# A change to a kernel

A Trainium2 kernel in Tile. Each change is traced through the code before it is run; then its result is given, and at the end why.

## The inputs

From the reference program:

~~~python
kernel_name = 'mk_cond_seq_d1_seqx_r2_4bd396'
~~~

The reference program's inputs, by name, type and shape:

~~~text
x: float32 [8, 1024, 512]
cond_1024: float32 [8, 512]
L0_cond_Wqkv: float32 [512, 1536]
L0_cond_Wproj: float32 [512, 512]
L0_cond_bproj: float32 [512]
L0_cond_W1: float32 [512, 2048]
L0_cond_b1: float32 [2048]
L0_cond_W2: float32 [2048, 512]
L0_cond_b2: float32 [512]
L0_cond_g1: float32 [512]
L0_cond_be1: float32 [512]
L0_cond_g2: float32 [512]
L0_cond_be2: float32 [512]
L0_cond_Wada: float32 [512, 3072]
L0_cond_bada: float32 [3072]
~~~

## The kernel

This version passes the check below. Parts that the changes do not touch are left out, as marked.

~~~python
from contextlib import ExitStack
import concourse.bass as bass
import concourse.tile as tile
from concourse import mybir
from concourse.bass import ts
from concourse.masks import make_causal_mask, make_identity
from concourse._compat import with_exitstack
F32 = mybir.dt.float32
BF16 = mybir.dt.bfloat16
AF = mybir.ActivationFunctionType
ALU = mybir.AluOpType
AX = mybir.AxisListType
# ... lines 13 to 36 left out
):
    nc = tc.nc
    B, T, D = x.shape
    HD = W1.shape[1]
    P = 128
    hd = D // H
    scale = float(hd) ** -0.5
    TB = 512
    NTT = TB // P
    NHALF = T // TB
    NC = D // P
# ... lines 48 to 50 left out
    NQ = HD // D
    HB = D // 2
# ... lines 53 to 57 left out
    xrp = ctx.enter_context(tc.tile_pool(name="xrp", bufs=2))
    pp = ctx.enter_context(tc.tile_pool(name="pp", bufs=1))
    rowp = ctx.enter_context(tc.tile_pool(name="rowp", bufs=1))
    tmp = ctx.enter_context(tc.tile_pool(name="tmp", bufs=2))
    small = ctx.enter_context(tc.tile_pool(name="small", bufs=2))
    kept = ctx.enter_context(tc.tile_pool(name="kept", bufs=1, space=bass.MemoryType.DRAM))
    ps_st = ctx.enter_context(tc.tile_pool(name="ps_st", bufs=1, space=PSUM))
    ps_po = ctx.enter_context(tc.tile_pool(name="ps_po", bufs=1, space=PSUM))
    ps_l = ctx.enter_context(tc.tile_pool(name="ps_l", bufs=1, space=PSUM))
    ctx.enter_context(tc.manual_schedule())
    blocks = [(b, h) for b in range(B) for h in range(NHALF)]
    NB = len(blocks)
    now = {"PE": 0.0, "DVE": 0.0, "ACT": 0.0, "POOL": 0.0, "SP": 0.0, "DMA": 0.0}
    written, left = {}, {}
    shape = [None]
    pool_spans = []
    NEVER = float("inf")
# ... lines 75 to 79 left out
    def due(reads=(), writes=()):
        t = 0.0
        for k in reads:
            t = max(t, written.get(k, 0.0))
        for k in writes:
            t = max(t, left.get(k, 0.0))
        return t
    def note(engine, ns, reads=(), writes=(), port=False):
        start = max(now[engine], due(reads, writes))
        if port:
            start = max([start] + [b for a, b in pool_spans if a <= start < b])
        end = start + ns
        now[engine] = end
        if engine == "POOL":
            pool_spans.append((start, end))
            del pool_spans[:-16]
        for k in reads:
            left[k] = max(left.get(k, 0.0), end + SYNC)
        for k in writes:
            written[k] = end + SYNC
        return end
    def note_dma(ns, reads=(), writes=(), after=0.0):
        begun = max(now["SP"], due(reads, ()), after)
        now["SP"] = begun + ISSUE
        now["DMA"] = max(begun + BEGIN, now["DMA"]) + ns
        for k in writes:
            written[k] = now["DMA"] + LAND
    def note_pe(ns, form, reads=(), writes=()):
        now["PE"] = max(now["PE"], due(reads, writes))
# ... lines 109 to 111 left out
        note("PE", ns, reads)
# ... lines 113 to 115 left out
    def note_act(ns, func, reads=(), writes=()):
        if func is not None and table[0] != func:
            table[0] = func
            ns += TABLE
        note("ACT", ns, reads, writes)
    def sooner(reads, writes, dve, act):
        t = due(reads, writes)
        return "DVE" if max(now["DVE"], t) + dve <= max(now["ACT"], t) + act else "ACT"
    margin = [1500]
    def either(out, a, b, op, reads, writes):
        n = 1
        for d in out.shape[1:]:
            n *= d
        on_dve, on_pool = 60 + 1.24 * n, 120 + 2.28 * n
        t = due(reads, writes)
        if max(now["DVE"], t) + on_dve + margin[0] < max(now["POOL"], t) + on_pool:
            nc.vector.tensor_tensor(out, a, b, op)
            note("DVE", on_dve, reads, writes, port=True)
        else:
            nc.gpsimd.tensor_tensor(out, a, b, op)
            note("POOL", on_pool, reads, writes)
    banks = [ps_l.tile([P, TB], F32, tag=f"l{i}", name=f"bank_{i}") for i in range(3)]
    live = [False] * len(banks)
    BANK = "a bank"
    def bank_at():
        free = [left.get(("l", i), 0.0) for i in range(3) if not live[i]]
        return min(free, default=NEVER)
    def lin_bank():
        i = min(
            (i for i in range(3) if not live[i]),
            key=lambda i: left.get(("l", i), 0.0),
        )
        live[i] = True
        return i
    def copy_out(dst, bank, src, writes=(), last=True):
        key = ("l", bank)
        if sooner([key], writes, 690, 585) == "DVE":
            nc.vector.tensor_copy(dst, src)
            note("DVE", 690, [key], writes)
        else:
            nc.scalar.copy(dst, src)
            note_act(585, None, [key], writes)
        live[bank] = not last
    def combine_out(out, bank, src, other, reads=(), writes=(), op=ALU.add, last=True):
        ready = due([("l", bank)], writes)
        if op is ALU.add and out is not other and max(now["DVE"], ready) > max(now["ACT"], ready) + 3500:
            nc.scalar.copy(out, src)
            note_act(585, None, [("l", bank)], writes)
            either(out, out, other, op, [*reads, *writes], writes)
        else:
            nc.vector.tensor_tensor(out, src, other, op)
            note("DVE", 690, [("l", bank), *reads], writes)
        live[bank] = not last
    def matmul(ps, lhsT, rhs, start, stop, reads=(), bank=None):
        for j in range(HPG):
            r = slice(j * hd, (j + 1) * hd)
            columns = lhsT[:, r] if len(lhsT.shape) == 2 else lhsT[:, j, :]
            nc.tensor.matmul(
                ps[r, :], columns, rhs, start=start, stop=stop, skip_group_check=True
# ... lines 175 to 178 left out
        note_pe(2 * COLUMN * n, "columns", reads, [] if bank is None else [("l", bank)])
    MM = 853
# ... lines 181 to 184 left out
    def quarter(w, i, kh, fh):
        r0, f0 = kh * HB, i * D + fh * HB
        if w is W2:
            r0, f0 = kh * (HD // 2) + i * HB, fh * HB
        return w[r0 : r0 + HB, f0 : f0 + HB].rearrange("(k p) n -> p k n", p=P)
    def mlp_steps(n):
        return [("u", n, i) for i in range(NQ)] + [("d", n, part) for part in range(4)]
    plan = {
        -1: [("mod", 0), ("mod", 1), ("sums", "k", 0), ("norm_columns_a",), ("at", 0)]
        + [("load_xa", 1), ("sums", "q", 0), ("k", 0), ("norm_a", 1), ("q", 0)]
        + [("sums", "v", 0), ("at", 1), ("v", 0)],
# ... lines 196 to 199 left out
    for w in range(1, NB):
        n = w - 1
        m = mlp_steps(n)
        even = blocks[n][1] == 0
        rows_a = [("rows", blocks[n][0], "a")] if even else []
        rows_m = [("rows", blocks[n][0], "m")] if even else []
        own = m[:1] + ([("load_xa", w + 2)] if w + 2 < NB else []) + m[1:3]
        own += [("norm_a", w + 2)] if w + 2 < NB else []
        if w == NB - 1:
            steps = late[:2] + rows_a + [("proj", n), ("mt", n)] + late[2:]
            steps += rows_m + own + m[3:5] + [("load_xr", w)]
            late = m[5:]
        else:
            steps = late + [("v", w)] + rows_a + [("proj", n), ("mt", n), ("k", w + 1)]
            if w > 3 and blocks[w][1]:
                steps = late[:-1] + rows_a + [("proj", n), ("mt", n)] + late[-1:] + [("k", w + 1)]
            if w == 2:
                steps = late + [("v", w), ("k", w + 1)] + rows_a + [("proj", n), ("mt", n)]
            if w == 1:
                steps = rows_a + [("k", w + 1), ("proj", n), ("mt", n)]
            early_v = [("v", w + 1)] if w > 2 and not blocks[w][1] else []
            steps += early_v + [("q", w + 1)] + rows_m + own
            at = [("at", w + 2)] if w + 2 < NB else []
            if blocks[w][1] == 0:
                steps += m[3:5] + [("load_xr", w)]
                late = m[5:6] + at + m[6:]
            else:
                steps += m[3:5] + [("load_xr", w)] + m[5:6] + at
                late = m[6:]
        plan[w] = steps
    n = NB - 1
# ... lines 231 to 240 stand in the diff
    AT = {"A11": (0, 0), "A12": (1, 0), "A22": (1, 1)}
    FULL = {"A11": (0, 0), "A12": (1, 0), "A21": (0, 1), "A22": (1, 1)}
    RAW = ((0, 0), (1, 0), (0, 1), (1, 1))
    GATES = {"a": (2, bproj), "m": (5, b2)}
    def raw_step(step):
        return step[0] in ("k", "q", "v") and step[1] == 0
    def pieces_of(step):
        kind = step[0]
        if kind == "mod":
            return [(Wada, step[1], kh, fh) for kh, fh in RAW]
        if kind == "gates":
# ... lines 252 to 258 stand in the diff
                (W2, i, *AT[a]) if a in AT else (W2, i, a)
                for a in DOWN_ORDER[step[2]]
                for i in range(NQ)
            ]
        if kind == "sums":
# ... lines 264 to 277 stand in the diff
    ring, used, taken = [], set(), [0]
    freed = {}
    def fetch():
        while len(ring) < len(order) and (len(ring) < RING or len(ring) - RING in used):
            i = len(ring)
            at = order[i]
            is_sum = isinstance(at[2], str)
            if is_sum and (id(at[0]), *at[1:]) not in kept_sums:
                return
            w = wp.tile([P, D], F32, tag="w", name=f"w_{i}")
            note_dma(680, [], [("w", i)], freed.get(i - RING, 0.0) + 300)
            if len(at) == 4:
                nc.sync.dma_start(w.rearrange("p (k n) -> p k n", n=HB), quarter(*at))
            elif is_sum:
                nc.sync.dma_start(w, kept_sums[id(at[0]), at[1], at[2]])
            else:
                nc.sync.dma_start(w, rows_of(*at))
            ring.append(w)
# ... lines 296 to 303 left out
    def release(*indices):
        used.update(indices)
# ... lines 306 to 308 left out
    def halves(i):
        return piece(i).rearrange("p (k n) -> p k n", n=HB)
    cond_sb = tmp.tile([P, TB], F32, tag="y", name="cond_sb")[:B, :]
    nc.sync.dma_start(cond_sb, cond)
    vecs = [(g1, NC), (be1, NC), (g2, NC), (be2, NC), (bproj, NC), (b2, NC), (b1, NF), (bada, NMOD)]
    n_rows = sum(n for _, n in vecs)
    rows = tmp.tile([P, TB], F32, tag="y", name="rows")[:n_rows, :P]
    at, r0 = [], 0
    for v, n in vecs:
        nc.scalar.dma_start(rows[r0 : r0 + n, :], v.rearrange("(c p) -> c p", p=P))
        at.append(r0)
        r0 += n
    O_G1, O_BE1, O_G2, O_BE2, O_BPROJ, O_B2, O_B1, O_BADA = at
    by_pe = {"a0", "a1", "m0", "m1", f"m{NB - 2}", f"m{NB - 1}"}
    Q = P // NTT
    def hat_tile(key):
        return tmp.tile([P, NTT, D], F32, tag="hat", name=f"hat_{key}", bufs=1)
    def load_x(n):
        b, h = blocks[n]
        rows = hat_tile(f"a{n}")
        written["hat free"] = NEVER
        for t in range(NTT):
# ... lines 331 to 335 left out
            note_dma(3600, [], [("x", f"a{n}")])
# ... lines 337 to 355 left out
    cond_act = tmp.tile([P, TB], F32, tag="top", name="cond_act", bufs=1)[:B, :]
# ... lines 357 to 370 left out
    def modulation(i):
        at = take(4)
# ... lines 373 to 375 left out
        part = {kf: halves(j) for kf, j in zip(RAW, at)}
        yield [("w", i) for i in at], [BANK]
        bank = lin_bank()
        pm = banks[bank][:, : NC * B].rearrange("p (c b) -> p c b", b=B)
        for c in range(NC):
            for k in range(NC):
                w = part[k // 2, c // 2][:, k % 2, ts(c % 2, P)]
                matmul(pm[:, c, :], w, condT[:, k, :], k == 0, k == NC - 1, [("w", i) for i in at], bank)
                note("PE", 90)
                yield [], []
        release(*at)
        combine_out(
# ... lines 388 to 390 left out
            cols[:, O_BADA + i * NC : O_BADA + (i + 1) * NC].unsqueeze(2).to_broadcast([P, NC, B]),
        )
    def half(i, size):
        return slice(i * size, (i + 1) * size)
    def spread(o):
        return cols[:, o : o + NC].unsqueeze(2).to_broadcast([P, NC, B])
    def norm_columns(name, shift_at, gain_at, o_g, o_b):
# ... lines 398 to 401 left out
        nc.vector.tensor_tensor(gain, one_plus, spread(o_g), ALU.mult)
        nc.vector.tensor_tensor(shift, one_plus, spread(o_b), ALU.mult)
# ... lines 404 to 406 left out
    gate_rows = {}
    kept_rows = {}
    def gates(kind):
        i, bias = GATES[kind]
        at = take(4)
# ... lines 412 to 414 left out
        part = {kf: halves(j) for kf, j in zip(RAW, at)}
        b_gate = tmp.tile([P, D], F32, tag="y", name=f"b_gate_{kind}")[:B, :]
        b_out = tmp.tile([P, D], F32, tag="y", name=f"b_out_{kind}")[:B, :]
        nc.sync.dma_start(b_gate, bada[i * D : (i + 1) * D].unsqueeze(0).to_broadcast([B, D]))
        nc.sync.dma_start(b_out, bias.unsqueeze(0).to_broadcast([B, D]))
        note_dma(200)
        note_dma(200)
        yield [("w", i) for i in at], [BANK]
        bank = lin_bank()
        ps = banks[bank][:B, :]
        for fh in range(2):
            for k in range(NC):
                if fh + k:
                    yield [], []
                nc.tensor.matmul(
                    ps[:, half(fh, HB)], condT[:, k, :], part[k // 2, fh][:, k % 2, :],
                    start=fh + k == 0, stop=k == NC - 1, skip_group_check=True,
                )
                note_pe(2 * COLUMN * HB, "columns", [], [("l", bank)])
        release(*at)
        combine_out(b_gate, bank, ps, b_gate)
        nc.vector.tensor_tensor(b_out, b_out, b_gate, ALU.mult)
        note("DVE", 700, [], [("gate", kind)], port=True)
        for name, row in ((f"g{kind}", b_gate), (f"gb{kind}", b_out)):
            kept_rows[name] = kept.tile([B, D], F32, tag=f"kept_{name}", name=f"kept_{name}")
            nc.sync.dma_start(kept_rows[name], row)
            note_dma(200, [("gate", kind)])
    def gate_broadcasts(b, kind):
        name = f"g{kind}"
        row = rowp.tile([P, D], F32, tag=f"row{name}", name=f"row_{name}_{b}")
        nc.sync.dma_start(row, kept_rows[name][b : b + 1, :].to_broadcast([P, D]))
        gate_rows[name] = row
        note_dma(900, [], [("row", name)])
    def bias_row(n, kind):
        b = blocks[n][0]
        row = rowp.tile([P, D], F32, tag="rowgb", name=f"row_gb{kind}_{n}")
        nc.sync.dma_start(row, kept_rows[f"gb{kind}"][b : b + 1, :].to_broadcast([P, D]))
        gate_rows[f"gb{kind}"] = row
        note_dma(900, ["rowgb free"], [("row", f"gb{kind}", n)])
    jobs = []
    def add_job(job, reads, first=False):
        at = sum(1 for other in jobs if other[2]) if first else len(jobs)
        jobs.insert(at, (job, reads, first))
    def run_jobs(everything=False):
        while jobs and (
            everything or (now["DVE"] <= now["PE"] and due(jobs[0][1]) <= now["PE"])
        ):
            jobs.pop(0)[0]()
    act_jobs = []
    def run_act_jobs(everything=False):
        while act_jobs and (
            everything or (min(now["ACT"], now["DVE"]) <= now["PE"] + 1500 and due(act_jobs[0][1]) <= now["PE"])
        ):
            act_jobs.pop(0)[0]()
    pool_jobs = []
    def run_pool_jobs(everything=False):
        while pool_jobs and (
            everything or (now["POOL"] <= now["PE"] and due(pool_jobs[0][1]) <= now["PE"])
        ):
            pool_jobs.pop(0)[0]()
    excursions = []
    alone = [True]
    def excursion(job, reads, first=False):
# ... lines 478 to 481 left out
    def run_excursions(limit=None):
        n = len(excursions) if limit is None else min(limit, len(excursions))
        for _ in range(n):
            excursions.pop(0)[0]()
    def hurry():
        while jobs and due(jobs[0][1]) <= now["PE"] + 500:
            jobs.pop(0)[0]()
        while act_jobs and due(act_jobs[0][1]) <= now["PE"] + 500:
            act_jobs.pop(0)[0]()
        while excursions and due(excursions[0][1]) <= now["PE"] + 500:
            excursions.pop(0)[0]()
    hats = {}
    def normalize(tiles, key, sources):
        for t in range(NTT):
            written["hat", key, t] = NEVER
        free = ["hat free"] if key[0] == "m" else []
# ... lines 498 to 500 left out
        def statistics(t):
            st = small.tile([P, nc.vector.BN_STATS_DIM], F32, tag="st", name=f"st_{key}_{t}")
            nc.vector.bn_stats(st, tiles[:, t, :])
            nc.vector.bn_aggr(mv[:, t, :], st)
            note("DVE", 850, [sources[t]], [("mv", key)])
# ... lines 506 to 513 left out
            for i in range(NTT):
                act_jobs.append((lambda i=i: apply_tile(i), [("rstd", key), *free]))
        def root():
# ... lines 517 to 519 left out
            nc.vector.scalar_tensor_tensor(offset, mv[:, :, 0], -1.0, rstd, ALU.mult, ALU.mult)
            note("DVE", 360, [("rstd", key)], [("rstd", key)], port=True)
        def power():
            nc.gpsimd.tensor_scalar(rstd, mv[:, :, 1], EPS, None, ALU.add)
            nc.gpsimd.tensor_tensor(rstd, rstd, minus_half, ALU.pow)
            nc.gpsimd.tensor_scalar(offset, mv[:, :, 0], -1.0, None, ALU.mult)
            nc.gpsimd.tensor_tensor(offset, offset, rstd, ALU.mult)
            note("POOL", 1500, [("mv", key)], [("rstd", key)])
        to = [None]
        def apply_tile(t):
# ... lines 530 to 532 left out
            reads, writes = [("rstd", key)], [("hat", key, t)]
            if (key == "a0" and t % 2) if alone[0] else sooner(reads, writes, 700, 800) == "DVE":
                nc.vector.tensor_scalar(
                    xh, xt, rstd[:, t : t + 1], offset[:, t : t + 1], ALU.mult, ALU.add
                )
                note("DVE", 700, reads, writes, port=True)
# ... lines 539 to 545 left out
    def normalize_tile(xt, key, t, source):
        mv = small.tile([P, 2], F32, tag="mv1", name=f"mv_{key}_{t}")
        rstd = small.tile([P, 1], F32, tag="rstd1", name=f"rstd_{key}_{t}")
        offset = small.tile([P, 1], F32, tag="offset1", name=f"offset_{key}_{t}")
        st = small.tile([P, nc.vector.BN_STATS_DIM], F32, tag="st", name=f"st_{key}_{t}")
        nc.vector.bn_stats(st, xt)
        nc.vector.bn_aggr(mv, st)
        note("DVE", 850, [source], [("mv", key, t)])
        nc.scalar.activation(rstd, mv[:, 1:2], AF.Sqrt, bias=eps)
        note_act(300, "sqrt", [("mv", key, t)], [("rstd", key, t)])
        written["hat", key, t] = NEVER
        def apply():
            nc.vector.reciprocal(rstd, rstd)
            nc.vector.scalar_tensor_tensor(offset, mv[:, 0:1], -1.0, rstd, ALU.mult, ALU.mult)
            note("DVE", 360, [("rstd", key, t)], [("rstd", key, t)], port=True)
# ... lines 561 to 563 left out
            note_act(800, None, [("rstd", key, t)], [("hat", key, t)])
        return apply
    def turn(key, rows, xm):
        small_blocks = xm.rearrange("p c n -> p (c n)")
        by_tile = small_blocks.rearrange("p (m h t i) -> p h m t i", m=NTT, h=NC, t=NTT)
        written["blocks", key] = NEVER
        def turn_tile(t):
            into = by_tile[:, :, :, t, :]
            nc.vector.transpose(into, rows[:, t, :].rearrange("p (h m i) -> p h m i", m=NTT, i=Q))
            done = [("blocks", key)] if t == NTT - 1 else []
            note("DVE", 620, [("hat", key, t)], done)
        for t in range(NTT):
            add_job(lambda t=t: turn_tile(t), [("hat", key, t)], key[0] == "m")
        yield [("blocks", key)], []
        held = kept.tile([P, NTT * D], F32, tag=f"held_{turns[0] % 2}", name=f"held_{key}")
        turns[0] += 1
        nc.sync.dma_start(held, small_blocks)
        note_dma(2600, [("blocks", key)], [("held", key)])
        yield [("held", key)], []
        for m in range(NTT):
            some = held[:, ts(m, D)].rearrange("(a i) d -> i a d", i=Q)
            nc.sync.dma_start(rows[ts(m, Q), :, :], some)
            note_dma(1250, [("held", key)], [("turned", key)])
        yield [("turned", key)], []
    HOLDING = 8000
    turns = [0]
    def modulated(key, gain, shift, b, guards):
        for t in ("B11", "B21", "B22", "T1", "T2", "T3", "T4"):
            written[key, t] = NEVER
        turned = key not in by_pe
        if turned:
            yield [*(("hat", key, t) for t in range(NTT)), *guards], []
# ... lines 596 to 603 stand in the diff
            "B11": xm[:, one, left_half],
            "B21": xm[:, two, left_half],
            "B22": xm[:, two, right_half],
            "T1": xm[:, one, right_half],
            "T2": sums[:, 0, :, :],
            "T3": sums[:, 1, :, :],
            "T4": sums[:, 2, :, :],
        }
        xm_of[key] = part
        at = {t: (key, t) for t in part}
        if turned:
            yield from turn(key, got, xm)
        for c in range(NC):
            if turned:
                if c:
                    yield [("turned", key)], []
                source, out = ("turned", key), xm[:, c, :].rearrange("p (a x) -> p a x", x=P)
                values = got[:, :, ts(c, P)]
                if key[0] == "m":
                    out = xm[:, c, :].rearrange("p (t a x) -> p t a x", t=2, a=NTT)
                    values = values.rearrange("p a (t x) -> p t a x", t=2)
            else:
                if c:
                    yield [("hat", key, 0)], [BANK]
                bank = lin_bank()
                source, out, values = ("l", bank), xm[:, c, :], banks[bank]
                for t in range(NTT):
                    if t:
                        yield [("hat", key, t)], []
                    nc.tensor.transpose(banks[bank][:, ts(t, P)], got[:, t, ts(c, P)], ident)
                    note_pe(TR, "whole", [("hat", key, t)], [("l", bank)])
            writes = [at["B11"], at["T1"]] if c < 2 else [at["B21"], at["B22"]]
            if sooner([source], writes, 770, 780) == "DVE":
                nc.vector.tensor_scalar(
                    out, values, gain[:, c, b : b + 1], shift[:, c, b : b + 1],
                    ALU.mult, ALU.add,
                )
                note("DVE", 770, [source], writes, port=turned)
# ... lines 642 to 649 left out
            if c == NC - 1 and key[0] == "a":
                written["hat free"] = 0.0
            if c == 1:
                nc.vector.tensor_tensor(part["T1"], part["T1"], part["B11"], ALU.subtract)
                note("DVE", 700, [at["B11"], at["T1"]], [at["T1"]], port=True)
        nc.vector.tensor_tensor(part["T2"], part["B22"], part["T1"], ALU.subtract)
        note("DVE", 700, [at["B22"], at["T1"]], [at["T2"]], port=True)
        for out, a, b in (("T3", "T2", "B11"), ("T4", "B21", "T2")):
            either(part[out], part[a], part[b], ALU.subtract, [at[a], at[b]], [at[out]])
    def accumulate(pairs, reads=(), close=True, uses=(), free=False):
        yield [*reads, *(("w", i) for i in uses[:1])], [BANK]
        bank = lin_bank()
        for i, (lhsT, rhs) in enumerate(pairs):
            if i:
                yield [], []
            landed = [("w", i) for i in uses[i : i + 1]]
            matmul(banks[bank], lhsT, rhs, i == 0, close and i == len(pairs) - 1, [*reads, *landed], bank)
            if free:
                freed[uses[i]] = now["PE"]
        return bank
    qTs, kTs, vs = {}, {}, {}
    projected, valued = set(), set()
# ... lines 672 to 678 stand in the diff
        nc.sync.dma_start(at, piece)
        note_dma(680, reads)
    def weight_sums(step, part):
        w, i = source_of(step)
        stage = act.tile([P, NC, TB], F32, tag="hT", name=f"sums_{step[0]}_{i}", bufs=NQ)
        got = {"A11": part[0, 0], "A12": part[1, 0], "A21": part[0, 1], "A22": part[1, 1]}
        for j, (out, a, b, op) in enumerate(SUMS):
            got[out] = stage[:, j, :].rearrange("p (k n) -> p k n", n=HB)
            nc.gpsimd.tensor_tensor(got[out], got[a], got[b], op)
            keys = [("sums", *step, x) for x in (a, b)]
            note("POOL", 1290, keys, [("sums", *step, out)])
            keep(w, i, out, stage[:, j, :], [("sums", *step, out)])
        return got
# ... lines 692 to 698 stand in the diff
            got = {}
            for j, kf in enumerate(RAW):
# ... lines 701 to 708 stand in the diff
                load(*todo.pop(0))
            w, i, got, ready = loaded.pop(0)
            if (w is W2, i) == (True, 0):
# ... lines 712 to 720 stand in the diff
            if not everything and (
                now["PE"] < prepared[0][1] or min(now["POOL"], now["DVE"]) > now["PE"]
            ):
                return
            try:
                prepared[0][1] = next(prepared[0][0])
            except StopIteration:
                prepared[0] = None
                written["prepared"] = 0.0
    summed = {}
    def sum_weights(step):
        at = take(4)
        part = {kf: halves(j) for kf, j in zip(RAW, at)}
        w = weight_sums(step, part)
# ... lines 735 to 741 stand in the diff
            at, w = summed.pop(step)
            at_of = {}
        else:
            at = take(len(ORDER))
            w = {}
            at_of = dict(zip(ORDER, at))
        def product(a, t, bank=None):
            start = bank is None
            reads = [(x, t)] + ([("sums", *step, a)] if raw and a[0] == "S" else [])
            reads += [("w", at_of[a])] if a in at_of else []
            for i in range(2):
                for k in range(2):
                    if i + k:
                        yield [], []
                    elif start:
                        yield reads, [BANK]
                        bank = lin_bank()
                    else:
                        yield reads, [("l", bank)]
                    if a in at_of and a not in w:
                        w[a] = halves(at_of[a])
                    first, second = w[a][:, k, :], xm_of[x][t][:, k, :]
                    lhsT, rhs = (second, first) if row else (first, second)
                    matmul(
                        banks[bank][:, ts(i, HB)], lhsT[:, ts(i, P)], rhs,
                        start and i + k == 0, k == 1, reads, bank,
                    )
            if a in at_of:
                release(at_of[a])
            return bank
        def blocks_of(bank):
# ... lines 773 to 778 stand in the diff
        copy_out(p1, a, blocks_of(a), [k1], last=False)
        before = tail_key[0]
# ... lines 781 to 787 stand in the diff
        u2 = partial("u2")
# ... lines 789 to 806 stand in the diff
            done()
        written[key] = NEVER
        tail_key[0] = key
        start(tail())
    def project_T(step, store, pool, tag, done):
        n = step[1]
        if tag == "kT" and n == 3:
            dst = act.tile([P, NC, TB], F32, tag="hT", name=f"{tag}_early_{n}", bufs=NQ)
            done = lambda: start(move_k(n))
        else:
            dst = pool.tile([P, NC, TB], F32, tag=tag, name=f"{tag}_{n}")
        store[n] = dst
        yield from strassen(
            step,
            f"a{n}",
            lambda f, t: dst[:, half(f, 2), half(t, HB)],
            (tag, n),
            False,
            done,
        )
    def project_v(step):
        n = step[1]
        early = n == 2
        if not early:
            yield [("free for v", n)], []
        def valued_now():
            valued.add(n)
            written["v done", n] = 0.0
            if early:
                start(move_v(n))
        if early:
            v = act.tile([P, NTT, D], F32, tag="hT", name=f"v_early_{n}", bufs=NQ)
        else:
            v = kvp.tile([P, NTT, D], F32, tag="v", name=f"v_{n}", bufs=2)
        vs[n] = v
        yield from strassen(
            step,
            f"a{n}",
            lambda f, t: v[:, half(t, 2), half(f, HB)],
# ... lines 846 to 849 left out
    def move_k(n):
        yield [("free for v", n - 1)], []
# ... lines 852 to 854 left out
        yield [("kT moved", n)], []
        kTs[n] = k
    def move_v(n):
        yield [("free for v", n)], []
        v = kvp.tile([P, NTT, D], F32, tag="v", name=f"v_{n}", bufs=2)
        nc.sync.dma_start(v, vs[n])
        written["v moved", n] = now["PE"] + LANDING
        yield [("v moved", n)], []
        vs[n] = v
    residual = {}
    y_count, y_keys = [0], {}
    def y_key(kind, new=False):
        if kind not in y_keys or new:
            y_keys[kind] = ("y", y_count[0] % 2)
            y_count[0] += 1
        return y_keys[kind]
# ... lines 871 to 877 stand in the diff
        tiles = [residual[n][:, t, :] for t in range(NTT)]
        last = n == NB - 1
        begun = []
        def begin(t):
            bank = yield from accumulate(
                [(attT[:, c, ts(t, P)], piece(at[c])) for c in range(NC - 1)], [("att", n)], False
            )
            begun.append(bank)
        for t, xt in enumerate(tiles):
            if pool_jobs and not last:
                pool_jobs.pop(0)[0]()
            if last:
                while len(begun) <= max(t, 1):
                    yield from begin(len(begun))
                bank = begun[t]
                yield [("att", n, t)], []
                matmul(
                    banks[bank], attT[:, NC - 1, ts(t, P)], piece(at[NC - 1]), False, True,
                    [("att", n, t)], bank,
                )
            else:
                bank = yield from accumulate(
                    [(attT[:, c, ts(t, P)], piece(at[c])) for c in range(NC)],
                    [("att", n)], uses=at, free=t == NTT - 1,
                )
            y = tmp.tile([P, D], F32, tag="y", name=f"y_{n}_{t}", bufs=2)
            ky = y_key("proj", True)
            combine_out(y, bank, banks[bank], gate_rows["ga"], [("row", "ga")], [ky], ALU.mult)
            if last:
                run_pool_jobs(True)
                nc.vector.tensor_tensor(xt, xt, y, ALU.add)
                note("DVE", 700, [ky, ("xr", n, t)], [("xr", n, t)], port=True)
                following = normalize_tile(xt, f"m{n}", t, ("xr", n, t))
# ... lines 911 to 913 left out
            else:
                add_to(xt, y, [ky], [("xr", n, t)])
        if last:
            pending()
        release(*at)
        run_pool_jobs(True)
        def next_row():
            yield ["rowgb free"], []
            bias_row(n, "m")
        written["row", "gbm", n] = NEVER
        start(next_row())
        if not last:
            normalize(residual[n], f"m{n}", [("xr", n, t) for t in range(NTT)])
    def up(step):
        _, n, q = step
# ... lines 929 to 936 left out
        def finished():
            if q == NQ - 1:
                written["m used", n] = 0.0
            excursion(gelu, [("h", n, q)], first=True)
        if (n, q) == (0, 0):
            yield ["prepared up"], []
        if (n, q) == (NB - 1, 0):
            yield [("down done", n - 1)], []
        written["g", n, q] = NEVER
        hT = act.tile([P, NC, TB], F32, tag="hT", name=f"hT_{n}_{q}", bufs=NQ)
        hTs[n, q] = hT
        yield from strassen(
            step,
            f"m{n}",
            lambda f, t: hT[:, half(f, 2), half(t, HB)],
# ... lines 952 to 956 left out
    def settle(n, f, t, y, ky):
        c = half(f, HB)
        gate = gate_rows["gm"][:, c].unsqueeze(1).to_broadcast([P, 2, HB])
        keys = [("xr", n, 2 * t), ("xr", n, 2 * t + 1)]
        add_to(y, gate, [("row", "gm")], [ky], ALU.mult)
        add_to(residual[n][:, half(t, 2), c], y, [ky], keys)
    unstored = {}
    def some_rows(of, n, t):
        b, h = blocks[n]
        rows = of[b, h * TB + 2 * t * P : h * TB + (2 * t + 2) * P, :]
        return rows.rearrange("(t p) d -> p t d", p=P)
    def store(n, t):
        unstored.setdefault(n, 2)
        def when_added():
            yield [("xr", n, 2 * t), ("xr", n, 2 * t + 1)], []
            nc.sync.dma_start(some_rows(out, n, t), residual[n][:, half(t, 2), :])
            note_dma(1500, [("xr", n, 2 * t), ("xr", n, 2 * t + 1)])
# ... lines 974 to 977 left out
    def load_xr(n):
        if n > 1:
            yield [("stored", n - 2)], []
        xr = xrp.tile([P, NTT, D], F32, tag="xr", name=f"xr_{n}")
        residual[n] = xr
        for t in range(2):
            nc.sync.dma_start(xr[:, half(t, 2), :], some_rows(x, n, t))
            note_dma(1500, [], [("xr", n, 2 * t), ("xr", n, 2 * t + 1)])
        if n > 0:
            yield [("xr", n - 1, t) for t in range(NTT)], []
        bias_row(n, "a")
        row = ("row", "gba", n)
        def add(t):
            add_to(xr[:, t, :], gate_rows["gba"], [row], [("xr", n, t)])
            if t == NTT - 1:
                written["rowgb free"] = due([("xr", n, i) for i in range(NTT)])
        for t in range(NTT):
            pool_jobs.append((lambda t=t: add(t), [("xr", n, t), row]))
        written["xr begun", n] = 0.0
    def down(n, part):
        left_half, right_half = slice(0, HB), slice(HB, TB)
        at = iter(take(NQ * len(DOWN_ORDER[part])))
        places = {
            "B11": (0, left_half), "B12": (0, right_half),
            "B21": (1, left_half), "B22": (1, right_half),
        }
        def combine(engine, out, a, b):
            for q in range(2):
                views = [hTs[n, 2 * places[o][0] + q][:, :, places[o][1]] for o in (out, a, b)]
                if engine is nc.vector:
                    engine.tensor_tensor(*views, ALU.subtract)
                    note("DVE", 1250, [(n, a), (n, b)], [(n, out)], port=True)
                else:
                    either(*views, ALU.subtract, [(n, a), (n, b)], [(n, out)])
        def product(operand):
# ... lines 1013 to 1015 left out
            for i in range(NQ):
                p = next(at)
                for k in range(2):
# ... lines 1019 to 1022 left out
                    for m in range(2):
                        if bank is None:
# ... lines 1025 to 1028 left out
                        matmul(
                            banks[bank][:, ts(m, HB)],
                            hT[:, ts(m, P)] if f"m{n}" in by_pe else hT[:, m],
                            halves(p)[:, k, :],
                            c + m == 0, c == 2 * NQ - 1, [*reads, ("w", p)], bank,
                        )
                release(p)
            return bank, banks[bank].rearrange("p (i n) -> p i n", n=HB)
        def last_product(u3, next_pieces):
            kh, tokens = places["B21"]
            c = half(1, HB)
            gate = gate_rows["gm"][:, c]
            xr = residual[n]
            b, h = blocks[n]
# ... lines 1043 to 1067 left out
        def stage(kind, tag, bufs=1):
            return tmp.tile([P, 2, HB], F32, tag=tag, name=f"{kind}_d_{n}", bufs=bufs)
        def key(kind):
            return {"u1": "p1", "u3": "p1", "u5": "u4", "u2": "u2"}.get(kind) or y_key(kind)
        got = partials
        if part == 0:
# ... lines 1074 to 1078 left out
            bank, ps = yield from product("B11")
            got["u1"] = stage("p1", "p1")
            copy_out(got["u1"], bank, ps, [key("u1")])
            bank, ps = yield from product("B12")
            got["u5"] = stage("p5", "u4")
            copy_out(got["u5"], bank, ps, [key("u5")])
        elif part == 1:
            bank, ps = yield from product("B22")
# ... lines 1087 to 1091 left out
            bank, ps = yield from product("B21")
# ... lines 1093 to 1097 left out
        elif part == 2:
            bank, ps = yield from product("B22")
            u2 = got["u2"] = stage("u2", "u2")
# ... lines 1101 to 1104 left out
        else:
            u2, u5 = got["u2"], got["u5"]
            bank, ps = yield from product("B11")
# ... lines 1108 to 1115 left out
            bank, ps = yield from product("B21")
# ... lines 1117 to 1125 left out
        kind = step[0]
# ... lines 1127 to 1185 left out
    def start(it):
        thread = [it, None]
        sides.append(thread)
        advance(thread)
    def wait_of(need):
        reads, writes = need
# ... lines 1192 to 1197 left out
    def linear_wait():
        return min((wait_of(thread[1]) for thread in threads()), default=NEVER)
    def work():
        if linear_wait() == NEVER:
# ... lines 1202 to 1205 left out
        if linear_wait() == NEVER:
            run_preparation(True)
        assert linear_wait() < NEVER
        before = spent[0]
        advance(min(threads(), key=lambda thread: wait_of(thread[1])))
# ... lines 1211 to 1227 left out
    def step_aside(reads, writes):
        while threads():
            if linear_wait() == NEVER:
                hurry()
            own, other = wait_of((reads, writes)), linear_wait()
# ... lines 1233 to 1296 left out
        reads = [("qT", n), ("kT", n - h + parts[0][1])]
# ... lines 1298 to 1309 left out
        for some in (range(HPG - 1), range(HPG - 1, HPG)):
# ... lines 1311 to 1379 left out
        for _ in range(4):
# ... lines 1381 to 1385 left out
    def maxima_rows():
        while rows_due:
# ... lines 1388 to 1398 left out
            row = tmp.tile([P, TB], BF16, tag="mrow", name=f"mrow_{n}_{g}")
# ... lines 1400 to 1406 left out
    def weights_T(n, g, parts):
        h = blocks[n][1]
        qT = qTs[n]
        reads = [("qT", n), ("kT", n)] + [("mrow", n, gg) for gg in {part[3] for part in parts}]
        step_aside(reads, ["st"])
        st = ps_st.tile([P, HPG, TB], F32, tag="st", name=f"st_{n}_{g}_{parts[0][0]}")
        for k, c0, w, gg in parts:
            row = m_rows[n, gg]
# ... lines 1415 to 1437 left out
        slot = free_p.pop(0)
# ... lines 1439 to 1458 left out
        reads = [("p", slot), ("v", n - h + parts[-1][0] // NTT)]
# ... lines 1460 to 1463 left out
        for k, c0, w, _ in parts:
# ... lines 1465 to 1476 left out
    def finish(n, g):
        run_jobs(True)
        acc, slot = totals.pop((n, g))
        more = unadded if (n, g) == first_end else []
        step_aside([("acc", n, g), *(("p", slot) for *_, slot in more)], [BANK])
        bank = lin_bank()
        terms = [(0, TB, acc, slot)] + [(c0, w, pT, slot) for parts, pT, slot in more for _, c0, w, _ in parts]
        for i, (c0, w, term, held) in enumerate(terms):
# ... lines 1485 to 1497 left out
        live[bank] = False
        nc.scalar.copy(top, outs.pop((n, g)))
        note_act(585, None, ["po"], ["top"])
        part = TB // 4
# ... lines 1502 to 1533 left out
    def add_weights(n, g, parts, pT, slot):
# ... lines 1535 to 1538 left out
        for _, c0, w, _ in parts:
            for j in range(HPG):
                into = acc[:, j, TB - w :]
                keys = [("p", slot)], [("acc", n, g), ("p", first)]
# ... lines 1543 to 1600 left out
    def close(n, g, parts, pT, slot, last):
        until(lambda: n - blocks[n][1] + parts[-1][0] // NTT in valued)
        own, other = [[part for part in parts if (part[3] == g) == of] for of in (True, False)]
# ... lines 1604 to 1649 left out
    for _ in range(len(TRIANGLE)):
# ... lines 1651 to 1682 left out
_OUTS = [((8, 1024, 512), "float32")]
def kernel(**inputs):
# ... lines 1685 to 1691 left out
    for name in _INS:
        a = _np.ascontiguousarray(inputs[name])
        arrays[f"in_{name}_dram"] = a
        args.append(
            nc.dram_tensor(
# ... lines 1697 to 1699 left out
    for i, (shape, dtype) in enumerate(_OUTS):
        dt = _mybir.dt.from_np(_np.dtype(dtype))
        args.append(nc.dram_tensor(f"out_{i}_dram", shape, dt, kind="ExternalOutput").ap())
# ... lines 1703 to 1705 left out
    got = tuple(r.results[0][f"out_{i}_dram"] for i in range(len(_OUTS)))
    return got[0]
~~~

## The check

Each version is built for the chip and then run in the instruction-level simulator with its race detector on. The run must end, and the outputs must be finite and agree with the reference within bounds. A version can fail by a data race, a semaphore race, a deadlock, NaN or inf, wrong values, a read of memory that it has not written, or a refusal by the build. The simulator fills memory that was never written with NaN and refuses most reads of bytes that still belong to an earlier tile. Tile gives a tile its slot at its first write; tiles of one tag take their slots in the order in which the code first writes them, while other ready work may be reordered; a deadlock over slots is found when the kernel is built. The race detector takes semaphore waits and drains, with what follows from them, as order. Queue order serves between TensorE's matmuls and transposes, except in the row-tile case below; on another engine it does not order a compute instruction's write after an earlier compute instruction's read, whatever the distance. It also counts as data races, when nothing orders them, two engines on one PSUM bank and 32-partition quadrant, reads included; two matmuls from different row tiles of one tiling mode into one bank and quadrant; and two Pool instructions in which different Q7 cores both read or both write the same 16 partitions, the cores being counted from each operand's start partition. A wait on an engine's compute instruction covers its earlier compute instructions. Most reads of SBUF or PSUM bytes last written under another tensor's name are refused, padding included.

## Change 1, to the kernel above

~~~diff
--- before.py
+++ after.py
@@ -231,10 +231,14 @@
     plan[NB] = late[:-1] + [("beside", late[-1]), ("proj", n), ("mt", n)] + mlp_steps(n)
     kept_sums = {}
     column_source = {"k": (Wqkv, 1), "q": (Wqkv, 0), "v": (Wqkv, 2)}
+    def by_quarters(n):
+        return 0 < n < NB - 1 and (blocks[n][1])
     def source_of(step):
         kind = step[0]
         if kind == "u":
             return W1, step[-1]
+        if kind == "proj":
+            return Wproj, 0
         return column_source[kind]
     ORDER = ("A11", "A12", "S2", "S1", "S3", "S4", "A22")
     DOWN_ORDER = (("A11", "S1"), ("S4", "A12"), ("S2",), ("S3", "A22"))
@@ -252,7 +256,7 @@
             return [(Wada, GATES[step[1]][0], kh, fh) for kh, fh in RAW]
         if kind == "beside":
             return pieces_of(step[1])
-        if kind == "proj":
+        if kind == "proj" and not by_quarters(step[1]):
             return [(Wproj, 0, k) for k in range(NC)]
         if kind == "d":
             return [
@@ -264,14 +268,13 @@
             return [(*source_of(step[1:]), kh, fh) for kh, fh in RAW]
         if raw_step(step):
             return []
-        if kind in ("k", "q", "v", "u"):
+        if kind in ("k", "q", "v", "u", "proj"):
             w, i = source_of(step)
             return [(w, i, *AT[a]) if a in AT else (w, i, a) for a in ORDER]
         return []
     order = [at for w in range(-1, NB + 1) for step in plan[w] for at in pieces_of(step)]
     costs = {"at": 16 * TR, "mt": 16 * TR, "gates": 4 * MM, "mod": 32 * TR}
-    costs.update({kind: 16 * MM for kind in ("proj",)})
-    costs.update({kind: 14 * MM for kind in ("k", "q", "v", "u")})
+    costs.update({kind: 14 * MM for kind in ("k", "q", "v", "u", "proj")})
     def planned_time(w):
         parts = sum(8 * MM * len(DOWN_ORDER[step[2]]) for step in plan[w] if step[0] == "d")
         return parts + sum(costs.get(step[0], 0) for step in plan[w])
@@ -596,8 +599,11 @@
         else:
             yield [("hat", key, 0), *guards], [BANK]
         got = hats.pop(key)
-        xm = act.tile([P, NC, TB], F32, tag="xm", name=f"xm_{key}")
-        sums = act.tile([P, 3, 2, HB], F32, tag="t", name=f"t_{key}")
+        if key in m_tiles:
+            xm, sums = m_tiles.pop(key)
+        else:
+            xm = act.tile([P, NC, TB], F32, tag="xm", name=f"xm_{key}")
+            sums = act.tile([P, 3, 2, HB], F32, tag="t", name=f"t_{key}")
         one, two = slice(0, 2), slice(2, 4)
         left_half, right_half = slice(0, HB), slice(HB, TB)
         part = {
@@ -672,7 +678,7 @@
     xm_of, hTs, hidden = {}, {}, set()
     SUMS = (("S1", "A21", "A22", ALU.add), ("S2", "S1", "A11", ALU.subtract),
             ("S3", "A11", "A21", ALU.subtract), ("S4", "A12", "S2", ALU.subtract))
-    LABEL = {id(Wqkv): "qkv", id(W1): "up", id(W2): "down"}
+    LABEL = {id(Wqkv): "qkv", id(W1): "up", id(W2): "down", id(Wproj): "proj"}
     def keep(w, i, a, piece, reads):
         at = kept.tile([P, D], F32, tag=f"kept_{LABEL[id(w)]}_{i}_{a}", name=f"kept_{LABEL[id(w)]}_{i}_{a}")
         kept_sums[id(w), i, a] = at
@@ -692,7 +698,7 @@
     IN_PLACE = (("A22", "A21", "A22", ALU.add, "S1"), ("A21", "A11", "A21", ALU.subtract, "S3"),
                 ("A11", "A22", "A11", ALU.subtract, "S2"), ("A12", "A12", "A11", ALU.subtract, "S4"))
     def preparation():
-        todo = [(w, i) for w in (W1, W2) for i in range(NQ)]
+        todo = [(W1, i) for i in range(NQ)] + [(W2, i) for i in range(NQ)] + [(Wproj, 0)]
         loaded = []
         def load(w, i):
             stage = act.tile([P, NC, TB], F32, tag="hT", name=f"prep_{LABEL[id(w)]}_{i}", bufs=NQ)
@@ -701,8 +707,8 @@
                 a = next(a for a in ("A11", "A12", "A21", "A22") if FULL[a] == kf)
                 got[a] = stage[:, j, :]
                 nc.sync.dma_start(got[a].rearrange("p (k n) -> p k n", n=HB), quarter(w, i, *kf))
-                note_dma(680, [], [("prep", w is W2, i, a)])
-            loaded.append((w, i, got, due([("prep", w is W2, i, a) for a in got])))
+                note_dma(680, [], [("prep", LABEL[id(w)], i, a)])
+            loaded.append((w, i, got, due([("prep", LABEL[id(w)], i, a) for a in got])))
         load(*todo.pop(0))
         while loaded:
             if todo:
@@ -712,9 +718,9 @@
                 written["prepared up"] = 0.0
             for out, a, b, op, name in IN_PLACE:
                 yield ready
-                keys = [("prep", w is W2, i, a), ("prep", w is W2, i, b)]
-                either(got[out], got[a], got[b], op, keys, [("prep", w is W2, i, out)])
-                keep(w, i, name, got[out], [("prep", w is W2, i, out)])
+                keys = [("prep", LABEL[id(w)], i, a), ("prep", LABEL[id(w)], i, b)]
+                either(got[out], got[a], got[b], op, keys, [("prep", LABEL[id(w)], i, out)])
+                keep(w, i, name, got[out], [("prep", LABEL[id(w)], i, out)])
     prepared = [None]
     def run_preparation(everything=False):
         while prepared[0] is not None:
@@ -735,7 +741,7 @@
         w.update({a: part[kf] for a, kf in AT.items()})
         summed[step] = at, w
     tail_key = [None]
-    def strassen(step, x, dest, target, row, done):
+    def strassen(step, x, dest, target, row, done, settled=None):
         name = "_".join(map(str, step))
         raw = raw_step(step)
         if raw:
@@ -773,6 +779,13 @@
             return banks[bank].rearrange("p (i n) -> p i n", n=HB)
         def partial(kind):
             return tmp.tile([P, 2, HB], F32, tag=kind, name=f"{kind}_{name}", bufs=1)
+        def deliver(f, t, bank, other=None, reads=(), last=True):
+            if settled is not None:
+                settled(f, t, bank, blocks_of(bank), other, reads, last)
+            elif other is None:
+                copy_out(dest(f, t), bank, blocks_of(bank), [target], last)
+            else:
+                combine_out(dest(f, t), bank, blocks_of(bank), other, reads, [target], last=last)
         k1, k2, k4 = "p1", "u2", "u4"
         a = yield from product("A11", "B11")
         p1 = partial("p1")
@@ -781,7 +794,7 @@
         early = written.get(before, 0.0) == NEVER
         if early:
             a = yield from product("A12", "B21", a)
-            copy_out(dest(0, 0), a, blocks_of(a), [target])
+            deliver(0, 0, a)
         b = yield from product("S2", "T2")
         if written.get(before, 0.0) == NEVER:
             yield [before], []
@@ -789,18 +802,18 @@
         combine_out(u2, b, blocks_of(b), p1, [k1], [k2])
         if not early:
             a = yield from product("A12", "B21", a)
-            copy_out(dest(0, 0), a, blocks_of(a), [target])
+            deliver(0, 0, a)
         c = yield from product("S1", "T1")
         u4 = partial("u4")
         combine_out(u4, c, blocks_of(c), u2, [k2], [k4], last=False)
         d = yield from product("S3", "T3")
-        combine_out(dest(1, 1), d, blocks_of(d), u4, [k4], [target], last=False)
+        deliver(1, 1, d, u4, [k4], False)
         key = ("tail", *step)
         def tail():
             yield from product("S4", "B22", c)
-            combine_out(dest(0, 1), c, blocks_of(c), u2, [k2], [target])
+            deliver(0, 1, c, u2, [k2])
             yield from product("A22", "T4", d)
-            combine_out(dest(1, 0), d, blocks_of(d), u2, [k2], [target])
+            deliver(1, 0, d, u2, [k2])
             if raw:
                 release(*at)
             written[key] = 0.0
@@ -871,7 +884,68 @@
     LANDING = 10000
     def add_to(xt, other, reads, writes, op=ALU.add):
         either(xt, xt, other, op, [*reads, *writes], writes)
+    m_tiles = {}
+    def project_quarters(n):
+        key = f"p{n}"
+        for t in range(NTT):
+            written["hat", f"m{n}", t] = NEVER
+        written["row", "gbm", n] = NEVER
+        yield [("attended", n), ("xr begun", n)], []
+        attT = qTs[n]
+        one, two = slice(0, 2), slice(2, 4)
+        left_half, right_half = slice(0, HB), slice(HB, TB)
+        part = {
+            "B11": attT[:, one, left_half],
+            "B12": attT[:, one, right_half],
+            "B21": attT[:, two, left_half],
+            "B22": attT[:, two, right_half],
+        }
+        xm_of[key] = part
+        at = {t: (key, t) for t in ("B11", "B12", "B21", "B22", "T1", "T2", "T3", "T4")}
+        for t in part:
+            written[at[t]] = written.get(("att", n), 0.0)
+        for t in ("T1", "T2", "T3", "T4"):
+            written[at[t]] = NEVER
+        def sums_of():
+            yield [("v done", n + 1)], []
+            xm = act.tile([P, NC, TB], F32, tag="xm", name=f"xm_m{n}")
+            sums = act.tile([P, 3, 2, HB], F32, tag="t", name=f"t_m{n}")
+            m_tiles[f"m{n}"] = xm, sums
+            part["T1"] = xm[:, one, left_half]
+            part.update({f"T{i + 2}": sums[:, i, :, :] for i in range(3)})
+            for out, a, b in (("T1", "B12", "B11"), ("T2", "B22", "T1")):
+                nc.vector.tensor_tensor(part[out], part[a], part[b], ALU.subtract)
+                note("DVE", 700, [at[a], at[b]], [at[out]], port=True)
+            for out, a, b in (("T3", "T2", "B11"), ("T4", "B21", "T2")):
+                either(part[out], part[a], part[b], ALU.subtract, [at[a], at[b]], [at[out]])
+        start(sums_of())
+        def settled(f, t, bank, ps, other, reads, last):
+            for _ in range(2):
+                if pool_jobs:
+                    pool_jobs.pop(0)[0]()
+            c = half(f, HB)
+            gate = gate_rows["ga"][:, c].unsqueeze(1).to_broadcast([P, 2, HB])
+            y = tmp.tile([P, 2, HB], F32, tag="y", name=f"y_{n}_{f}_{t}", bufs=2)
+            ky = y_key("proj", True)
+            if other is None:
+                combine_out(y, bank, ps, gate, [("row", "ga")], [ky], ALU.mult, last=last)
+            else:
+                combine_out(y, bank, ps, other, reads, [ky], last=last)
+                add_to(y, gate, [("row", "ga")], [ky], ALU.mult)
+            keys = [("xr", n, 2 * t), ("xr", n, 2 * t + 1)]
+            add_to(residual[n][:, half(t, 2), c], y, [ky], keys)
+        def next_row():
+            yield ["rowgb free"], []
+            bias_row(n, "m")
+        def done():
+            run_pool_jobs(True)
+            start(next_row())
+            normalize(residual[n], f"m{n}", [("xr", n, t) for t in range(NTT)])
+        yield from strassen(("proj", n), key, None, None, True, done, settled)
     def project_out(n):
+        if by_quarters(n):
+            yield from project_quarters(n)
+            return
         at = take(NC)
         yield [("attended", n), ("xr begun", n)], []
         attT = qTs[n]
~~~

### Trace

1. Hunks in order.
 - `by_quarters(n)` selects middle blocks of odd half; `source_of` gains `proj`.
 - `pieces_of`: `proj` gives the seven `ORDER` pieces for those blocks, else `(Wproj, 0, k)`.
 - `costs`: numbers only, used by `planned_time`.
 - `modulated`: may take `xm`, `sums` from `m_tiles` (tags `xm`, `t`).
 - `LABEL`: adds `proj`, so new DRAM tags `kept_proj_0_*`.
 - `preparation`: a ninth stage, tag `hT`; keys renamed from `w is W2` to the label.
 - `strassen`: `settled`, and `deliver` in place of four direct evacuations.
 - `project_quarters`: Strassen over `attT`, gate and residual add, tag `y`, three linear banks.

2. Which blocks? `_OUTS` is (8, 1024, 512), so B=8, NHALF=2, NB=16. `0 < n < NB - 1 and blocks[n][1]` gives n = 1, 3, ..., 13. Block 15 keeps the old path, so the "beside" step and `last` code see no quarters. Even n keeps `rows_of`, with an integer third element, so `is_sum` is False there.

3. Are the weights right? `quarter(Wproj, 0, kh, fh)`: r0 = kh*256, f0 = fh*256, inside [512, 512], viewed as [128, 2, 256]. `AT` serves A11, A12, A22 from the raw matrix. S1 to S4 come from `kept_sums[id(Wproj), 0, ...]`, filled by `keep(w, i, name, ...)` in preparation with `IN_PLACE`, whose formulas match `SUMS`: S1 = A21+A22; S3 = A11-A21; S2 = S1-A11, written `A22 - A11` after A22 holds S1; S4 = A12-S2. The key is the same triple on both sides. `fetch` returns while a sum is absent, so no DMA can read an unwritten kept tile.

4. Does `take` keep ring order? Formerly `take(NC)` preceded the yield; now `strassen` takes after `yield [("attended", n), ("xr begun", n)]`. `project_v` also yields before its `strassen` takes. The new sides, `sums_of`, `next_row` and the tail, call no `take`; the tail uses `at_of` fixed earlier. Seven pieces are appended, seven taken, and each is released once in `product`.

5. Algebra. `sums_of`: T1 = B12-B11, T2 = B22-T1, T3 = T2-B11, T4 = B21-T2. `modulated` forms the same four, T1 there as `xm[:, one, right_half]` minus B11. With `row=True`, `lhsT` is the token part and `rhs` the weight, as in `project_v`; its dest is `v[:, half(t, 2), half(f, HB)]`, the same index as `residual[n][:, half(t, 2), c]`. The deliver pairs (0,0), (1,1), (0,1), (1,0) match the old `dest` pairs, with banks a, d, c, d and `last` True, False, True, True. Liveness of the banks is as before.

6. Operands. (0,0): `combine_out(y, bank, ps, gate, ..., ALU.mult)` goes to VectorE with one PSUM input, and the gate is an SBUF broadcast [P, 2, 256]. The Trainium skill's PSUM page allows VectorE at most one tensor input from PSUM; there is one. The others add u4 or u2 first, then `add_to(y, gate, ..., ALU.mult)` on SBUF only, legal on GpSimd too. `settle` has that same gate form. `y` is 512 fp32 per partition, as was the tag's old [P, D].

7. Is the residual complete before the statistics? The last delivery, (1,0), is in the tail; then `done()` flushes `run_pool_jobs(True)`, so the `gba` additions are emitted, and only then calls `normalize`. Additions commute, so popping two jobs per delivery is harmless. `start(next_row())` comes after the flush, so the bias row is replaced only behind its readers.

8. Could `modulated` for m{n} overwrite T1 or T4 while the tail still needs them? The tail reads `B22` and `T4`. `written["hat", f"m{n}", t] = NEVER` is set at the beginning of `project_quarters`, and `normalize` runs only in `done`, after both tail products are emitted. `modulated` yields on the hat for either path: all four tiles when turned, tile 0 for m1, which is in `by_pe`. So its writes follow in program order, and Tile orders the engines. `hats.pop(key)` comes after that too, and `m_tiles` is filled by then because T2 was needed.

9. Slots of `xm` and `t`. Take n=5, w=6: plan[6] is late (d2, d3 of 4), v6, proj 5, mt 5, k7, v7, q7. Then a6 and a7 hold tiles; at(8) comes later. m5 formerly came third in order at mt 5; now it comes third at proj 5, and no other `xm` tile is first written between. It needs a6's slot, whose last readers are in v6's tail. `yield [("v done", n + 1)], []` holds the emission until `valued_now`. For n=1, w=2: v2, k3, proj 1; a2 is last read by v2, `valued_now` for the early v also sets the key, and a3 stays live.
 Would `due` give 0.0 for that key if it were never set to NEVER? Then T1 on VectorE would wait for the slot while p1 could queue behind it, and the v6 tail would never be reached. The initial setting is not in the printed lines; the printed `written["v done", n] = 0.0` has meaning only against a NEVER, but this stays a residual risk.

10. If v6's tail is still pending after proj 5's A11·B11 and p1, `early` is True: A12·B21 and delivery (0,0) need none of T1 to T4. The next product yields on T2, NEVER until `sums_of` runs, so the tail of v6 goes first. Banks: c and d of v6 are held, and a is the third. (0,0) sets a free. No bank cycle.

11. Does the pending proj tail hold qT_n against q(n+2)? For w=6, k7 stands before q7 and its `strassen` yields on `before`. There the tail's `S4`·`B22` matmuls are emitted before any write into a new qT tile.

12. The ninth `hT` stage. `load(Wproj)` is emitted before the sums of W2 3 are formed, with four slots. Could hT_0_0 to hT_0_3 hold all four, while the load waits and W2 3's `keep` sits behind it on SP? The old code had the same shape one step earlier, with W2 3 loaded before W2 2's sums, so one further trip matters. Each trip holds two stages. `up(0, 0)` waits only for "prepared up", set when W2 0 is popped; three stages then remain to load instead of two. Whoever waits on "prepared" lies in lines left out. Preparation runs on POOL or DVE beside block 0's attention and plan[1] has k2, proj 0, mt 0 and q2 before the first up, about 58 large products, so a finish before hT_0_2 is likely but not shown.

13. Space: `xm`, `t`, `y`, `p1`, `u2`, `u4` and `hT` tiles keep their sizes and printed counts; new growth is four DRAM tiles of 256 KiB. PSUM gains no tile.

14. Weighing. No certain fault was met. The riskiest new access is the early T1 write into xm_m{n} in a slot read by v(n+1)'s tail, closed by `yield [("v done", n + 1)], []`; next is the tail's read of T4, closed by the NEVER on the hats. What remains is a possible slot deadlock from the ninth `hT` stage or an unset key. A pass is forecast.

Verdict before the run: it passes the check (chance of passing: 76 in 100).

### Result

The version passed the check. It also gave the right result on a Trainium2 chip.

## Why change 1 passed

A near version deadlocked:

~~~text
DeadlockException: Deadlock detected!
Tile u2_proj_4_12401 (needed by I-12402, InstTensorTensor from kernel.py::166) is waiting for a slot of tag 'u2' of pool 'tmp' (bufs=1); all of that tag's slots are held by u2_d_3_12333.
If the tiles on a line above must be live at the same time, raise bufs= for their tag or give some of them another tag.
  line 1777, in kernel: with _tile.TileContext(nc) as tc:
~~~

From that version to this one:

~~~diff
--- before.py
+++ after.py
@@ -233,5 +233,5 @@
     column_source = {"k": (Wqkv, 1), "q": (Wqkv, 0), "v": (Wqkv, 2)}
     def by_quarters(n):
-        return 0 < n < NB - 1
+        return 0 < n < NB - 1 and (blocks[n][1])
     def source_of(step):
         kind = step[0]
~~~

The place most easily broken is the single slot of tag `u2` (`bufs=1`). Strassen projection takes it with `u2 = partial("u2")`. `down` also fills it in part 2 (`u2 = got["u2"] = stage("u2", "u2")`) and reads it again in part 3 (`u2, u5 = got["u2"], got["u5"]`). No other holder may come between those parts.

For even n from 4 to 12, w = n + 1 is odd and above 3, so `steps = late[:-1] + rows_a + [("proj", n), ("mt", n)] + late[-1:] + [("k", w + 1)]` applies. There `late` ends in `d` parts 2 and 3 of n - 1, and `proj` stands between them. The old row-wise projection used no `u2`; the Strassen one does.

The near version had only `0 < n < NB - 1`. Its message names exactly this: `u2_proj_4_12401` waits while `u2_d_3_12333` holds the slot. Block 4 is the first so placed; w = 3 still puts all of `late` first.

Adding `and (blocks[n][1])` keeps odd n only. Then w is even, and `steps = late + [("v", w)] + rows_a + [("proj", n), ...` (or its w == 2 form) finishes part 3 before `proj`. The rule, one slot per live tile, comes from the message and `bufs=1`.

The trace in hindsight. The pass was forecast, but the deciding risk was not closed. Step 9 wrote the needed order, "late (d2, d3 of 4), v6, proj 5", yet used it only for `xm` and `t`. Step 10 tested only v6's tail, and step 13 only the size and count of `u2`, not who holds its slot. The clash of `u2` between `down` and a Strassen `proj` was not asked, nor why even blocks are excluded.

Step 12 is false in "about 58 large products": in units of `MM`, k 2, the still row-wise proj 0 and q 2 take 14 + 16 + 14 = 44 (the changed `costs` books 14 for any proj), besides 16 transposes for mt 0. Its waiter on "prepared", and step 9's initial `("v done", n + 1)`, rested on lines left out. The clean build and run settle both doubts against a deadlock here.

To carry over. When a step is switched to a routine that takes a one-slot tag, check every position of that step in the plan for a tile of the tag written before it and read after it. Test each branch that orders the steps, since block parity can decide the result.
